# A change to a kernel

A Trainium2 kernel in raw Bass. Each change is traced through the code before it is run; then its result is given, and at the end why.

## The inputs

The reference program's inputs, by name, type and shape:

~~~text
L0_attn_x: float32 [4, 1024, 256]
L0_attn_qkv_w: float32 [256, 768]
L0_attn_qkv_b: float32 [768]
L0_attn_gate_w: float32 [256, 256]
L0_attn_gate_b: float32 [256]
L0_attn_ln_g: float32 [256]
L0_attn_ln_b: float32 [256]
L0_ffn_w_q: float32 [256, 512]
L0_ffn_w_k: float32 [256, 512]
L0_ffn_w_gate: float32 [256, 64]
L0_ffn_value_experts: float32 [8, 8, 256, 64]
L0_ffn_output_experts: float32 [8, 8, 64, 256]
L1_attn_Wq: float32 [256, 256]
L1_attn_bq: float32 [256]
L1_attn_Wk: float32 [256, 256]
L1_attn_bk: float32 [256]
L1_attn_Wv: float32 [256, 256]
L1_attn_bv: float32 [256]
L1_attn_Wo: float32 [256, 256]
L1_attn_bo: float32 [256]
L1_attn_dp_w1: float32 [256, 128]
L1_attn_dp_b1: float32 [128]
L1_attn_ln_g: float32 [128]
L1_attn_ln_b: float32 [128]
L1_attn_dp_w2: float32 [128, 1]
L1_attn_dp_b2: float32 [1]
L1_attn_g_w1: float32 [1, 16]
L1_attn_g_b1: float32 [16]
L1_attn_g_w2: float32 [16, 1]
L1_attn_g_b2: float32 [1]
L1_ffn_w1_w: float32 [1024, 256]
L1_ffn_w1_s: float32 [1024]
L1_ffn_w2_w: float32 [1024, 256]
L1_ffn_w2_s: float32 [1024]
L1_ffn_h1_w: float32 [1024, 1024]
L1_ffn_h1_s: float32 [1024]
L1_ffn_h2_w: float32 [1024, 1024]
L1_ffn_h2_s: float32 [1024]
L1_ffn_w3_w: float32 [256, 1024]
L1_ffn_w3_s: float32 [256]
~~~

## The kernel

This version passes the check below. Parts that the changes do not touch are left out, as marked.

~~~python
from collections import namedtuple
from contextlib import ExitStack
import numpy as np
import concourse.bass as bass
from concourse import mybir
ALU = mybir.AluOpType
ACT = mybir.ActivationFunctionType
F32 = mybir.dt.float32
F32R = mybir.dt.float32r
BF16 = mybir.dt.bfloat16
AX_X = mybir.AxisListType.X
P = 128
D = 256
KC = D // P
SEQS = 4
T = 1024
NT = T // P
HALF = 512
NH = T // HALF
EPS = 1e-5
DEN_EPS = 1e-6
H0, DH0, NE = 8, 64, 8
SCALE0 = DH0 ** -0.5
H1, DH1 = 16, 16
SCALE1 = DH1 ** -0.5
G1 = 4
HPART = P // 2
HID = 1024
HC = HID // P
class Memory:
    def __init__(self, nc, ctx):
        def sb(name, shape, dt=F32):
            return ctx.enter_context(nc.sbuf_tensor("sb_" + name, shape, dt))
        self.ps = ctx.enter_context(nc.psum_tensor("sums", [P, 8 * HALF], F32))
        self.x = sb("x", [P, NT, D])
        self.nx = sb("nx", [P, NT, D])
        self.stats, self.moments = sb("stats", [P, NT, 6]), sb("moments", [P, NT, 2])
        self.sd, self.rstd, self.eps = sb("sd", [P, NT]), sb("rstd", [P, NT]), sb("eps", [P, 1])
        self.ident, self.ident16 = sb("ident", [P, P]), sb("ident16", [P, P], BF16)
        self.mask_kq, self.mask_qk = sb("mask_kq", [P, P], BF16), sb("mask_qk", [P, P], BF16)
        self.weights_copy, self.weights_copied, self.weights_given = None, None, []
        self.misfit = sb("misfit", [P, 1])
def bank(ps, n, lo=0, hi=HALF, rows=slice(0, P)):
    return ps[rows, n * HALF + lo:n * HALF + hi]
def halves(lo, hi):
    return [(max(lo, h * HALF), min(hi, (h + 1) * HALF)) for h in range(NH) if max(lo, h * HALF) < min(hi, (h + 1) * HALF)]
# ... lines 47 to 53 left out
def signals(nc, ctx, stage, names):
    return namedtuple(stage, names)(*(ctx.enter_context(nc.semaphore(f"{stage}_{n}")) for n in names.split()))
# ... lines 56 to 71 left out
        last = dve.bn_stats(m.stats[:, t, :], m.nx[:, t, :])
# ... lines 73 to 75 left out
        last = dve.bn_aggr(m.moments[:, t, :], m.stats[:, t, :])
# ... lines 77 to 127 left out
def copy_weights(sp, m):
    at = 0
    for given in m.weights_given:
        _p, c, n = given.shape
        sp.dma_start(m.weights_copy[:, at:at + c * n], given.rearrange("p c n -> p (c n)")).then_inc(m.weights_copied, 16)
        at += c * n
# ... lines 134 to 142 left out
def entry_copy(act, m, s, xT, affine=None):
    for t in range(NT):
# ... lines 145 to 149 left out
        else:
            last = act.copy(xT[:, :, t * P:(t + 1) * P],
# ... lines 152 to 160 left out
PASS1 = ("x_in transposed xT_ready gate_mm qk_mm v_mm gate_read half_gate k_gated min_ready relu_ready exp_ready v_read qkT_ready "
         "score_mm score_copied masked out_mm den rden y_ready")
def layer1(nc, ctx, m, I, src, dst):
    sb = lambda name, shape, dt=F32: ctx.enter_context(nc.sbuf_tensor("l1_" + name, shape, dt))
# ... lines 165 to 175 left out
    ld = signals(nc, ctx, "l1_load", "consts made masks weights ones hb")
# ... lines 177 to 180 left out
    def load(sp):
        for tile, name in ((m.ident[:, :], "ident"), (m.x[:, 0, 0:P], "mask_kq"), (m.x[:, 1, 0:P], "mask_qk")):
            sp.dma_start(tile, I[name]).then_inc(ld.consts, 16)
        pairs = [(wqkv, "wqkv"), (wgate, "wgate"), (bqkv, "bqkv"), (bgate, "bgate"), (bv, "bv"), (lng, "lng"), (lnb, "lnb")]
        for tile, name in pairs:
            sp.dma_start(tile[:], I[name]).then_inc(ld.weights, 16)
        sp.wait_ge(ld.weights, 16 * len(pairs))
# ... lines 188 to 191 left out
    def by_pool(pool):
        pool.memset(v[:, :, D:D + 2], 1.0).then_inc(ld.ones, 1)
        pool.wait_ge(ld.consts, 48)
        pool.tensor_copy(m.ident16[:, :], m.ident[:, :]).then_inc(ld.masks, 1)
        pool.tensor_copy(m.mask_kq[:, :], m.x[:, 0, 0:P]).then_inc(ld.masks, 1)
        pool.tensor_copy(m.mask_qk[:, :], m.x[:, 1, 0:P]).then_inc(ld.masks, 1)
        pool.wait_ge(ld.weights, 16 * 7)
# ... lines 199 to 206 left out
    with nc.Block() as block:
# ... lines 208 to 220 left out
        def _(pe):
# ... lines 222 to 236 left out
            for b, s in enumerate(passes):
# ... lines 238 to 257 left out
                for k in range(NT + 1):
                    if k < NT:
# ... lines 260 to 267 left out
                        last.then_inc(s.score_mm, 1)
                    if k >= 1:
                        t = k - 1
                        pe.wait_ge(s.masked, t + 1)
# ... lines 272 to 281 left out
        def _(act):
# ... lines 283 to 290 left out
            for b, s in enumerate(passes):
                for g in range(NG):
# ... lines 293 to 296 left out
                    for j in (2 * g, 2 * g + 1):
                        act.wait_ge(s.min_ready, j + 1)
                        act.activation(neg[:, j, :], neg[:, j, :], ACT.Exp).then_inc(s.exp_ready, 1)
                for k in range(NT):
                    act.wait_ge(s.score_mm, k + 1)
                    act.copy(AT[:, k, k * P:T], bank(m.ps, score_bank(k), k * P, T)).then_inc(s.score_copied, 1)
# ... lines 303 to 346 left out
        def _(pool):
            for b, s in enumerate(passes):
                for j in range(2 * NG):
                    n, c = divmod(j // 2, KC)
                    pool.wait_ge(s.exp_ready, j + 1)
# ... lines 352 to 354 left out
                for k in range(NT):
                    pool.wait_ge(s.score_copied, k + 1)
                    diag = AT[:, k, k * P:(k + 1) * P]
                    pool.affine_select(out=diag, in_=diag, compare_op=ALU.is_ge, fill=0.0, base=0, pattern=[[1, P]],
                                       channel_multiplier=-1).then_inc(s.masked, 1)
# ... lines 360 to 367 left out
ATTN2 = ("qk_mm qk_hi qk_parts max_mm max_read row_ready even_carried odd_carried score_mm exp_ready pv_mm o_read "
# ... lines 369 to 372 left out
def layer2(nc, ctx, m, I, src, dst):
    sb = lambda name, shape, dt=F32: ctx.enter_context(nc.sbuf_tensor("l2_" + name, shape, dt))
# ... lines 375 to 385 left out
    RK, RT = 4, 4
    kst, qst = sb("kst", [P, RK, T], F32R), sb("qst", [P, RK, T], F32R)
    krow, qrow = sb("krow", [P, RK, T], F32R), sb("qrow", [P, RK, T], F32R)
# ... lines 389 to 393 left out
    olo0 = kst[:, 0:2, :].rearrange("p a (e d) -> p (a e) d", d=D)
    quarters = lambda x: x.rearrange("p a (r n) -> p (a r) n", n=HALF)
    rhi, rlo = quarters(qst[:, 0:2, :]), quarters(qrow[:, 0:2, :])
# ... lines 397 to 405 left out
    prob = m.nx[:, :, :].rearrange("p (a t) d -> p a (t d)", a=2)
    xhi, xlo = qst[:, 2:4, :], qrow[:, 2:4, :]
    by_row = lambda x: x.rearrange("p a (c n) -> p a c n", c=KC)
    vhi, vlo = by_row(kst[:, 2:4, :]), by_row(krow[:, 2:4, :])
# ... lines 410 to 412 left out
    MASKS, AHEAD = 3, 3
# ... lines 414 to 421 left out
    ld = signals(nc, ctx, "l2_load", "weights ones sel")
# ... lines 423 to 430 left out
    def load(sp):
        pairs = [(wq, "wq2"), (wk, "wk2"), (wg, "wg2"), (prio, "prio"), (pick, "pick")]
        for tile, name in pairs:
            sp.dma_start(tile[:], I[name]).then_inc(ld.weights, 16)
        for h in range(2):
            sp.dma_start(ve[:, h, :, :], I["ve2"][:, :, h]).then_inc(ld.weights, 16)
        sp.wait_ge(ld.weights, 16 * (len(pairs) + 2))
# ... lines 438 to 444 left out
    def entry_take(act, t):
        act.wait_ge(s4.transposed, t + 1)
        act.copy(xT[:, :, t * P:(t + 1) * P], bank(m.ps, ENTRY, 0, D).rearrange("p (c q) -> p c q", c=KC)).then_inc(s4.xT_ready, 1)
# ... lines 448 to 474 left out
    def x_hi(act, t):
        cols = slice(t * P, (t + 1) * P)
        act.wait_ge(s4.xT_ready, t + 1)
        act.copy(xhi[:, :, cols], xT[:, :, cols]).then_inc(s1.x_hi, 1)
# ... lines 479 to 482 left out
    def first_value_hi(act):
        act.copy(vhi[:, 0, :, :], ve[:, 0, :, :]).then_inc(s1.ve_hi, 1)
    def first_value_lo(dve, c):
        if c == 0:
            dve.wait_ge(s1.ve_hi, 1)
        part = dve.tensor_tensor(vlo[:, 0, c, :], ve[:, 0, c, :], vhi[:, 0, c, :].bitcast(F32), ALU.subtract)
        if c == KC - 1:
            part.then_inc(s1.ve_lo, 1)
    def by_tensor(pe):
        for t in range(NT):
            entry_turn(pe, t)
        pe.wait_ge(ld.weights, 16 * 7)
# ... lines 495 to 504 left out
    def by_scalar(act):
# ... lines 506 to 510 left out
        act.wait_ge(ld.weights, 16 * 7)
        first_value_hi(act)
    def by_pool(pool):
# ... lines 514 to 516 left out
        pool.wait_ge(ld.weights, 16 * 7)
# ... lines 518 to 520 left out
    def warm(pe, at, times):
        for _ in range(times):
            pe.matmul(bank(m.ps, at), sel[:, 0, :], sel[:, 0:HALF // P, :], start=True, stop=True)
# ... lines 524 to 534 left out
    def route_hi(act, i):
# ... lines 536 to 538 left out
        act.copy(rhi[:, i % RT, :], routed[:, i % RT, :]).then_inc(s3.routed_hi, 1)
# ... lines 540 to 555 left out
    def hi_parts(act, c, j):
# ... lines 557 to 559 left out
        for odd in (0, 1):
            got, slot = bank(m.ps, PROJ, 0, HALF, half(odd)), (2 * c + odd) % RK
            if kind == "k":
                act.copy(kst[half(odd), slot, cols], got)
                last = act.copy(krow[half(0), slot, cols], got)
            else:
                for to in (0, 1):
                    last = act.copy(qst[half(to), slot, cols], got)
        last.then_inc(s2.qk_hi, 1)
    def lo_parts(dve, c, j):
# ... lines 570 to 572 left out
        for odd in (0, 1):
            got, slot = bank(m.ps, PROJ, 0, HALF, half(odd)), (2 * c + odd) % RK
            if kind == "k":
                last = dve.tensor_tensor(kst[half(1 - odd), slot, cols], got, kst[half(odd), slot, cols].bitcast(F32), ALU.subtract)
            else:
                last = dve.tensor_tensor(qrow[half(0), slot, cols], got, qst[half(odd), slot, cols].bitcast(F32), ALU.subtract)
# ... lines 579 to 581 left out
    def values():
# ... lines 583 to 592 left out
        with nc.Block() as block:
# ... lines 594 to 629 left out
            def _(act):
                def expert_hi(h):
# ... lines 632 to 634 left out
                    act.copy(vhi[:, h % 2, :, :], ve[:, h % 2, :, :]).then_inc(s.ve_hi, 1)
                def take_gates(n):
                    act.wait_ge(s.gates_turned, n + 1)
                    act.copy(gmT[:, n * HALF:(n + 1) * HALF], bank(m.ps, PROJ)).then_inc(s.gmT_ready, 1)
# ... lines 639 to 647 left out
            def _(dve):
                tiles = lambda x: x.rearrange("p (t n) -> p t n", t=NT)
                for n, (h, t) in enumerate(order):
# ... lines 651 to 654 left out
                    at = (t * H0 + h) * NE
                    dve.tensor_tensor(by_key(vm[:, n % VM, :]), by_key(bank(m.ps, n % RING)),
                                      gm[:, at:at + NE].unsqueeze(1).to_broadcast([P, DH0, NE]), ALU.mult).then_inc(s.value_masked, 1)
# ... lines 658 to 690 left out
    def attention(own, b):
        sb = lambda name, shape, dt=F32: own.enter_context(nc.sbuf_tensor(f"l2b_{name}_{b}", shape, dt))
# ... lines 693 to 697 left out
        through = lambda k: sum(kk <= k for kk, _lo, _hi in units)
# ... lines 699 to 703 left out
        has = lambda h: 0 <= h < H0
# ... lines 705 to 715 left out
        MAX, PV = 3, 5
# ... lines 717 to 720 left out
        with nc.Block() as block:
            @block.sync
            def _(sp):
# ... lines 724 to 731 left out
                for h in range(H0):
                    if h >= 2:
                        sp.wait_ge(carried[h % 2], carried_to(h - 2))
                    if h >= RK:
                        sp.wait_ge(s.score_mm, U * (h - RK + 1))
                    for k in range(NT):
                        t = NT - 1 - k
                        sp.wait_ge(s.max_read, NT * h + k + 1)
# ... lines 740 to 745 left out
                        if over >= 0 and k == ROW_OUT:
                            sp.wait_ge(s.o_read, over + 1)
# ... lines 748 to 758 left out
            def _(pe):
                def maxima(h, k):
# ... lines 761 to 766 left out
                    if h and k <= NT // 2:
                        pe.wait_ge(s.max_read, NT * h + k)
                    elif k >= 2:
                        pe.wait_ge(s.max_read, NT * h + k - 1)
                    for lo, hi in halves(0, (t + 1) * P):
                        pe.matmul(bank(m.ps, max_bank(h, k), lo, hi), qst[:, h % RK, t * P:(t + 1) * P], kst[:, h % RK, lo:hi],
                                  start=True, stop=True)
                    pe.matmul(bank(m.ps, max_bank(h, k), t * P, (t + 1) * P), m.ident16[:, :], m.mask_qk[:, :],
                              start=False, stop=True, skip_group_check=True).then_inc(s.max_mm, 1)
                def scores(h, k):
                    for n, (kk, lo, hi) in enumerate(units, U * h):
# ... lines 778 to 783 left out
                        if n >= 3:
                            pe.wait_ge(s.exp_ready, n - 2)
                        out, at = bank(m.ps, n % 3, 0, hi - lo), slice(k * P, (k + 1) * P)
                        pe.matmul(out, kst[:, h % RK, at], qst[:, h % RK, lo:hi], start=True, stop=False)
                        if lo == k * P:
                            pe.matmul(bank(m.ps, n % 3, 0, P), m.ident16[:, :], m.mask_kq[:, :], start=False, stop=False)
                        pe.matmul(out, krow[0:ROWS, h % RK, at], qrow[0:ROWS, h % RK, lo:hi], start=False,
                                  stop=True).then_inc(s.score_mm, 1)
                def weighted(h, k):
                    pe.wait_ge(s.exp_ready, U * h + through(k))
                    if k == 0 and h:
                        pe.wait_ge(s.o_read, h)
                    for lo, hi in halves(k * P, T):
                        last = pe.matmul(bank(m.ps, PV, lo, hi), vx[:, k, h // 2, DH0 * (h % 2):DH0 * (h % 2) + P], prob[:, k % 2, lo:hi], start=(k == 0),
                                         stop=True, skip_group_check=True)
                    last.then_inc(s.pv_mm, 1)
                for x in ticks:
# ... lines 801 to 813 left out
                    if x in MASK_AT:
                        pe.wait_ge(s.max_read, NT * H0)
                        mask(pe, MASK_AT[x])
            @block.scalar
            def _(act):
                def exps(h, k):
                    for n, (kk, lo, hi) in enumerate(units, U * h):
                        if kk != k:
                            continue
                        act.wait_ge(s.score_mm, n + 1)
                        if NT * h + k >= 2:
                            act.wait_ge(s.pv_mm, NT * h + k - 1)
                        act.activation(prob[:, k % 2, lo:hi], bank(m.ps, n % 3, 0, hi - lo), ACT.Exp,
                                       scale=SCALE0).then_inc(s.exp_ready, 1)
                def head_out(h):
                    act.wait_ge(s.pv_mm, NT * (h + 1))
                    if h >= 2:
                        act.wait_ge(s.o_ready, h - 1)
                    act.copy(od[:, h % 2, :], bank(m.ps, PV, 0, T)).then_inc(s.o_read, 1)
                for x in ticks:
# ... lines 834 to 840 left out
                    if x in SPLIT_HI:
                        es = slice(SPLIT_HI[x] * EH, (SPLIT_HI[x] + 1) * EH)
                        act.wait_ge(s.oe_in, 16)
                        act.copy(ohi0[:, es, :], oe[:, es, :]).then_inc(s3.oe_hi, 1)
# ... lines 845 to 848 left out
            def _(dve):
                for x in ticks:
                    h1, k1 = peaked_in(x)
                    if has(h1):
                        t = NT - 1 - k1
                        dve.wait_ge(s.max_mm, NT * h1 + k1 + 1)
                        dve.reduce_max(mx[:, h1, t:t + 1], bank(m.ps, max_bank(h1, k1), 0, (t + 1) * P), AX_X).then_inc(s.max_read, 1)
# ... lines 856 to 864 left out
                    if x in SPLIT_LO:
                        es = slice(SPLIT_LO[x] * EH, (SPLIT_LO[x] + 1) * EH)
                        dve.wait_ge(s3.oe_hi, SPLIT_LO[x] + 1)
                        dve.wait_ge(s.score_mm, U * (H0 - 2))
# ... lines 869 to 873 left out
            def _(pool):
                clear(pool, s1)
                clear(pool, s4)
                pool.memset(krow[DH0:ROWS, :, :].bitcast(F32), -1.0).then_inc(s.row_ready, 1)
# ... lines 878 to 897 left out
    def output_experts(own, b):
        sb = lambda name, shape, dt=F32: own.enter_context(nc.sbuf_tensor(f"l2c_{name}_{b}", shape, dt))
        ohi1 = krow[:, 0:2, :].rearrange("p a (e d) -> p (a e) d", d=D)
        olo1_first, olo1 = (x[:, RK - 1, :].rearrange("p (e d) -> p e d", d=D) for x in (kst, krow))
# ... lines 902 to 916 left out
        with nc.Block() as block:
# ... lines 918 to 948 left out
            def _(act):
                def expert_hi(c, j):
# ... lines 951 to 954 left out
                    act.copy(ohi_of(c, es), oe[:, es, :]).then_inc(s.oe_hi, 1)
# ... lines 956 to 971 left out
            def _(dve):
# ... lines 973 to 979 left out
                for i in range(AHEAD, len(blocks)):
# ... lines 981 to 988 left out
                    if i in stats_at:
                        part = stats_at[i]
                        if part == 0:
                            dve.wait_ge(sf.nx_in, 16)
                        for t in range(2 * part, 2 * part + 2):
# ... lines 994 to 1020 left out
            def _(pe):
                for i in range(AHEAD, len(blocks) + AHEAD):
# ... lines 1023 to 1031 left out
                    for j in range(HALF // P):
                        t, cols = n * (HALF // P) + j, slice(j * P, (j + 1) * P)
                        for r, w in ((rhi, ohi_of), (rhi, olo_of), (rlo, ohi_of)):
                            last = pe.matmul(m.ps[:, t * D:(t + 1) * D], r[:, k % RT, cols], w(c, expert(e))[:, 0, :],
                                             start=(c == e == 0 and t % 2 == 0 and r is rhi and w is ohi_of),
                                             stop=(c == H0 // 2 - 1 and e == NE - 1 and r is rlo), skip_group_check=True)
# ... lines 1038 to 1040 left out
                        entry_turn(pe, turn_at[i])
                    if i == LOGITS_AT:
                        gate_logits(pe)
    for b in range(SEQS):
        values()
        with ExitStack() as own:
            attention(own, b)
        with ExitStack() as own:
            output_experts(own, b)
    with nc.Block() as block:
        @block.sync
        def _(sp):
            sp.wait_ge(st.y_out, STORED)
        @block.vector
        def _(dve):
            dve.reduce_max(m.misfit[:, :], worst[:, :], AX_X)
# ... lines 1057 to 1063 stand in the diff
    GROUPS = H1 // G1
    R = 4 * DH1
    HPC = P // R
    QC = H1 // HPC
    HF = 128
    GF = 16
    wq, wk, wv, wo = sb("wq", [P, KC, D]), sb("wk", [P, KC, D]), sb("wv", [P, KC, D]), sb("wo", [P, KC, D])
    bq, bk, bv, bo = sb("bq", [P, KC]), sb("bk", [P, KC]), sb("bv", [P, D]), sb("bo", [P, D])
    w1 = sb("w1", [P, KC, HF])
    hv = sb("hv", [P, 4, HF])
    gv = sb("gv", [P, 3, GF])
    b2 = sb("b2", [P, 2])
# ... lines 1076 to 1082 stand in the diff
    s0 = signals(nc, ctx, "l3_first", FETCH)
    s1 = signals(nc, ctx, "l3_proj", PROJ3)
    s2 = signals(nc, ctx, "l3_attn", ATTN3)
    s3 = signals(nc, ctx, "l3_out", OUT3)
    sf = signals(nc, ctx, "l3_next", FETCH)
# ... lines 1088 to 1094 stand in the diff
                     (given_mask, "rowmask3")]
            for tile, name in pairs:
                sp.dma_start(tile[:], I[name]).then_inc(ld.weights, 16)
            sp.dma_start(given[:, :], I["select3"]).then_inc(ld.weights, 16)
            sp.wait_ge(ld.weights, 16 * (len(pairs) + 1))
        def by_pool(pool):
            pool.memset(vx[:, :, :, :], 1.0).then_inc(ld.ones, 1)
        def by_scalar(act):
# ... lines 1103 to 1110 stand in the diff
        xT = sb("xT", [P, KC, T])
        RZ = 4
        z, zhi, zlo = sb("z", [P, RZ, HALF]), sb("zhi", [P, RZ, HALF], F32R), sb("zlo", [P, RZ, HALF], F32R)
        v = sb("v", [P, NT, D])
        h = sb("h", [P, NT, HF])
        g = sb("g", [P, NT, GF])
        st, mom, sd, r = sb("st", [P, NT, 6]), sb("mom", [P, NT, 2]), sb("sd", [P, NT]), sb("r", [P, NT])
        drift, gate = sb("drift", [P, NT]), sb("gate", [P, NT])
        items = [(c, n, kind) for c in range(KC) for n in range(NH) for kind in (0, 1)]
        VECTOR_FROM = 3
        by_vector = lambda j: j % 2 == 1 and j // 2 >= VECTOR_FROM
        vectors_to = lambda j: sum(by_vector(jj) for jj in range(j + 1))
        scalars_to = lambda j: j + 1 - vectors_to(j)
        PROJ, HIDDEN, VALUE, WARM = 6, 4, 4, 8
        GELU_AFTER, G_GELU_AFTER, TANH_AFTER = 1, 2, 3
        def spread(j):
            c, n, kind = items[j // 2]
            at, first = 2 * (j % 2), 4 * c + 2 * (j % 2)
            return (m.ps[:, at * HALF:(at + 2) * HALF].rearrange("p (a n) -> p a n", a=2),
                    (kst if kind else qst)[:, first:first + 2, n * HALF:(n + 1) * HALF])
        s = s1
        with nc.Block() as block:
            @block.tensor
            def _(pe):
                entry_transpose(pe, m, s)
                for t in range(NT):
                    pe.wait_ge(s.xT_ready, t + 1)
                    for c in range(KC):
                        last = pe.matmul(bank(m.ps, HIDDEN, t * HF, (t + 1) * HF), xT[:, c, t * P:(t + 1) * P], w1[:, c, :],
# ... lines 1140 to 1151 left out
                for i, (c, n, kind) in enumerate(items):
# ... lines 1153 to 1155 left out
                    for j in (2 * i, 2 * i + 1):
# ... lines 1157 to 1160 left out
                        for a in range(2):
                            r = 2 * (j % 2) + a
                            pe.matmul(bank(m.ps, r), select[:, kind, 0, r, :], zhi[:, i % RZ, :], start=True, stop=False)
                            last = pe.matmul(bank(m.ps, r), select[:, kind, 1, r, :], zlo[:, i % RZ, :], start=False, stop=True)
# ... lines 1165 to 1174 left out
                for _ in range(WARM):
                    pe.matmul(bank(m.ps, PROJ), select[:, 0, 0, 0, :], select[:, 0, 0, :, :], start=True, stop=True)
            @block.scalar
            def _(act):
# ... lines 1179 to 1192 left out
                for i in range(len(items)):
                    if i + 2 < len(items):
                        split(i + 2)
                    for j in (2 * i, 2 * i + 1):
                        if not by_vector(j):
                            act.wait_ge(s.stack_mm, j + 1)
                            got, to = spread(j)
                            if items[i][2]:
                                act.activation(to, got, ACT.Identity, bias=krow[:, 0:1]).then_inc(s.act_stacked, 1)
                            else:
                                act.copy(to, got).then_inc(s.act_stacked, 1)
# ... lines 1204 to 1209 left out
                    if i == TANH_AFTER:
                        act.wait_ge(s.gate_in, 1)
                        act.activation(gate[:, :], drift[:, :], ACT.Tanh, bias=b2[:, 1:2]).then_inc(s.gate_ready, 1)
# ... lines 1213 to 1222 left out
            def _(dve):
                step = Chain(dve, s.chain)
                over_t = lambda row, w: row.unsqueeze(1).to_broadcast([P, NT, w])
                over_f = lambda col, w: col.unsqueeze(2).to_broadcast([P, NT, w])
                def stack(i):
# ... lines 1228 to 1230 left out
                    if items[i][2]:
                        dve.tensor_scalar(to, got, krow[:, 0:1], None, ALU.add).then_inc(s.dve_stacked, 1)
# ... lines 1233 to 1242 left out
                step(dve.tensor_tensor(h[:, :, :], bank(m.ps, HIDDEN, 0, NT * HF).rearrange("p (t f) -> p t f", t=NT),
                                       over_t(hv[:, 0, :], HF), ALU.add))
# ... lines 1245 to 1253 left out
                step(dve.tensor_tensor(h[:, :, :], h[:, :, :], over_t(hv[:, 1, :], HF), ALU.mult))
                dve.tensor_tensor(h[:, :, :], h[:, :, :], over_t(hv[:, 2, :], HF), ALU.add).then_inc(s.hn_ready, 1)
# ... lines 1256 to 1258 left out
                step(dve.tensor_tensor(h[:, :, :], h[:, :, :], over_t(hv[:, 3, :], HF), ALU.mult))
                step(dve.tensor_reduce(drift[:, :], h[:, :, :], AX_X, ALU.add))
                step(dve.tensor_scalar(drift[:, :], drift[:, :], b2[:, 0:1], None, ALU.add))
                step(dve.tensor_tensor(g[:, :, :], over_f(drift[:, :], GF), over_t(gv[:, 0, :], GF), ALU.mult))
                dve.tensor_tensor(g[:, :, :], g[:, :, :], over_t(gv[:, 1, :], GF), ALU.add).then_inc(s.g_ready, 1)
                value(2)
                dve.wait_ge(s.g_gelu, 1)
                step(dve.tensor_tensor(g[:, :, :], g[:, :, :], over_t(gv[:, 2, :], GF), ALU.mult))
# ... lines 1267 to 1271 left out
                        dve.wait_ge(s.gate_ready, 1)
                        for t in range(VECTOR_FROM):
                            gated(t)
                    gated(i)
    def attention(own, oraw, b):
        sb = lambda name, shape, dt=F32: own.enter_context(nc.sbuf_tensor(f"l3b_{name}_{b}", shape, dt))
        s = s2
        TPH = HALF // P
        LAG, AHEAD, RB, WARM, CARRIES, RP = 2, 4, 5, 2, 8, 4
        peak = sb("peak", [P, RP, 2, TPH], F32R)
        low, high = sb("low", [P, 2, 2, TPH]), sb("high", [P, 2, 2, TPH])
        prob = sb("prob", [P, RB, 2, 2, HALF])
        chunks = [(0, 0), (1, 0), *((g, 1) for g in range(GROUPS)), (2, 0), (3, 0)]
        subs = [(2 * g + j, n) for g, n in chunks for j in range(2)]
        keys = [[0, 3, 1, 2], [0, 7, 1, 6, 2, 5, 3, 4]]
        steps = [(c, k) for c, (g, n) in enumerate(chunks) for k in keys[n]]
# ... lines 1288 to 1293 stand in the diff
        shifted = (s.even_shifted, s.odd_shifted)
        scored = [0]
        for c, k in steps:
            lo, hi = span(c, k)
            scored.append(scored[-1] + 2 * (hi - lo))
        peaked = [0]
        for _u, _t, lo, hi in tiles:
            peaked.append(peaked[-1] + hi - lo)
        first_pair = last_tile(1) + 1 + AHEAD
        begun = lambda c: scored[steps.index((c, 0))]
        needed = lambda c: peaked[min(last_tile(2 * c + 1) + 1 + AHEAD, len(tiles))]
        corners = [(0, peaked[first_pair]), (begun(2), needed(2)), (begun(3), needed(3)), (begun(5), needed(5)), (begun(6), needed(6)),
                   (begun(7), peaked[-1])]
        def wanted(x):
            for (x0, y0), (x1, y1) in zip(corners, corners[1:]):
                if x <= x1:
                    return y0 + (y1 - y0) * (x - x0) / (x1 - x0)
            return peaked[-1]
        tiles_to = [min(max(first_pair, sum(v < wanted(x) for v in peaked)), len(tiles)) for x in scored]
        finish_in = {steps.index((c, keys[n][-1])): c for c, (g, n) in enumerate(chunks)}
        SCORE, PV, MAX = 3, 3, 4
        def rows(a):
            return slice(R * a, R * a + R)
        def max_pair(i):
            return m.ps[:, (MAX + 2 * (i % 2)) * HALF:(MAX + 2 * (i % 2) + 2) * HALF].rearrange("p (a n) -> p a n", a=2)
        with nc.Block() as block:
            @block.sync
            def _(sp):
                for u, (p, n) in enumerate(subs):
                    if u >= 2:
                        sp.wait_ge(shifted[u % 2], carried(u - 2))
                    for j in range(TPH):
                        if n:
                            sp.wait_ge(s.combined, combined_to(u, j))
                        else:
                            sp.wait_ge(s.max_read, last_tile(u) - TPH + j + 2)
                        at = n * HALF + j * P
                        for a in range(2):
                            sp.dma_start(qst[R * a + R // 2:R * a + R // 2 + 1, p, at:at + P].bitcast(F32),
                                         peak[:, u % RP, a, j:j + 1].bitcast(F32)).then_inc(shifted[u % 2], 16)
                fetch_load(sp, m, sf, src[(b + 1) % SEQS])
            @block.tensor
            def _(pe):
                def maxima_part(i, a):
                    u, t, lo, hi = tiles[i]
                    p, n = subs[u]
                    if i >= 2:
                        pe.wait_ge(s.max_read, i - 1)
                    at = MAX + 2 * (i % 2) + a
# ... lines 1343 to 1352 stand in the diff
                    p, n = subs[2 * c + j]
                    lo, hi = span(c, k)
                    part = 4 * i + 2 * j + a
# ... lines 1356 to 1374 stand in the diff
                        last = pe.matmul(bank(m.ps, PV, lo - n * HALF, hi - n * HALF, slice(32 * h, 32 * h + 32)),
                                         vx[:, k, G1 * g + h, :], prob[:, i % RB, h // 2, h % 2, 0:hi - lo],
                                         start=(k == 0), stop=True, skip_group_check=True)
                    last.then_inc(s.pv_mm, 1)
                def maxima(i, a):
                    last = maxima_part(i, 1 - a)
                    if a == 0:
                        return
                    last.then_inc(s.max_mm, 1)
                def warm(at, a):
                    pe.matmul(bank(m.ps, at), select[rows(a), 0, 0, 0, :], select[rows(a), 0, 0, :, :], start=True, stop=True)
                for i in range(tiles_to[0]):
                    for a in range(2):
                        maxima(i, a)
                    for _ in range(WARM):
                        for a in range(2):
                            warm(a, a)
                for i in range(len(steps)):
                    now = list(range(tiles_to[i], tiles_to[i + 1]))
                    share = (now[:(len(now) + 1) // 2], now[(len(now) + 1) // 2:])
                    for j in range(2):
                        for a in range(2):
# ... lines 1397 to 1399 left out
                            elif i > steps.index((len(chunks) - 1, 0)):
# ... lines 1401 to 1406 left out
                for i in range(len(steps) - LAG, len(steps)):
                    weighted(i)
            @block.scalar
            def _(act):
                def out(c):
                    g, n = chunks[c]
                    act.wait_ge(s.pv_mm, steps.index((c, keys[n][-1])) + 1)
                    act.copy(oraw[:, g, n * HALF:(n + 1) * HALF], bank(m.ps, PV)).then_inc(s.o_read, 1)
                for i, (c, k) in enumerate(steps):
# ... lines 1416 to 1418 left out
                    for j in range(2):
                        for a in range(2):
                            part = 4 * i + 2 * j + a
                            act.wait_ge(s.score_mm, part + 1)
                            if i >= RB:
                                act.wait_ge(s.pv_mm, i - RB + 1)
                            act.activation(prob[:, i % RB, j, a, 0:hi - lo], bank(m.ps, part % SCORE, 0, hi - lo), ACT.Exp,
                                           scale=SCALE1).then_inc(s.exp_ready, 1)
                out(len(chunks) - 1)
            @block.vector
            def _(dve):
                for i, (u, t, lo, hi) in enumerate(tiles):
                    p, n = subs[u]
                    out = (peak[:, u % RP] if n == 0 else (low if lo == 0 else high)[:, u % 2])[:, :, t % TPH]
                    if n == 0 and u >= RP:
                        dve.wait_ge(shifted[u % 2], carried(u - RP))
                    dve.wait_ge(s.max_mm, i + 1)
                    dve.reduce_max(out, max_pair(i)[:, :, 0:hi - lo], AX_X).then_inc(s.max_read, 1)
                    joined = slice(0, TPH - 1) if t % TPH == TPH - 2 else slice(TPH - 1, TPH)
                    if n and hi == (t + 1) * P and t % TPH >= TPH - 2:
                        dve.wait_ge(s.max_read, i + 1)
                        if u >= RP:
                            dve.wait_ge(shifted[u % 2], carried(u - RP))
                        dve.tensor_tensor(peak[:, u % RP, :, joined], low[:, u % 2, :, joined], high[:, u % 2, :, joined],
                                          ALU.max).then_inc(s.combined, 1)
                fetch_stats(dve, m, sf)
# ... lines 1445 to 1450 stand in the diff
        rden = sb("rden", [P, 2, H1])
        o = sb("o", [P, 2, D])
        oT = sb("oT", [P, 2, KC, P])
        s = s3
        with nc.Block() as block:
            @block.tensor
            def _(pe):
                for step in range(NT + 2):
                    if step < NT:
                        t = step
                        if t >= 2:
                            pe.wait_ge(s.o_ready, t - 1)
                        for g in range(GROUPS):
                            last = pe.transpose(bank(m.ps, t % 2, g * P, (g + 1) * P), oraw[:, g, t * P:(t + 1) * P], m.ident[:, :])
                        last.then_inc(s.turned, 1)
# ... lines 1466 to 1483 left out
            def _(act):
                fetch_sd(act, m, sf)
                for t in range(NT):
# ... lines 1487 to 1489 left out
                    act.copy(oT[:, t % 2, :, :], bank(m.ps, 2 + t % 2, 0, D).rearrange("p (c q) -> p c q", c=KC)).then_inc(s.oT_ready, 1)
# ... lines 1491 to 1519 left out
    for b in range(SEQS):
        with ExitStack() as own:
            projections(own, b)
        with ExitStack() as own:
            oraw = own.enter_context(nc.sbuf_tensor(f"l3_oraw_{b}", [P, GROUPS, T], F32))
# ... lines 1525 to 1534 left out
def layer4(nc, ctx, m, I, src, dst):
    sb = lambda name, shape, dt=F32: ctx.enter_context(nc.sbuf_tensor("l4_" + name, shape, dt))
    weights = [sb(name, [P, c, n], F32R) for name, c, n in WEIGHTS4]
    w1, w2, h1, h2, w3 = weights
# ... lines 1539 to 1544 left out
    RT, RB, OUTS = 3, 6, HALF // P
# ... lines 1546 to 1551 left out
    ld = signals(nc, ctx, "l4_load", LOAD4)
# ... lines 1553 to 1556 left out
    def at(n, stage, o):
# ... lines 1558 to 1567 left out
    with nc.Block() as block:
        @block.tensor
        def _(pe):
# ... lines 1571 to 1588 left out
            def wait_free(i):
                n, r = divmod(i - RB, per_n)
# ... lines 1591 to 1594 left out
            def run(passes):
                def product(i, w, kc, o, hi, lo, ready=None):
                    if i >= RB:
                        wait_free(i)
                    for c in range(kc):
                        if ready is not None:
                            pe.wait_ge(*split_done(ready + c))
                        for part in (hi, lo):
                            last = passes(bank(m.ps, i % RB), w[:, c, o * P:(o + 1) * P], part(c), c == 0 and part is hi,
                                          c == kc - 1 and part is lo)
# ... lines 1605 to 1607 left out
                for n in range(UNITS):
                    x = n % 2
                    pe.wait_ge(s.xT_ready, OUTS * (n + 1))
                    for o in range(HC):
                        for j, w in enumerate((w1, w2)):
                            product(at(n, 0, o) + j, w, KC, o, lambda c: xhi[:, x, c, :], lambda c: xlo[:, x, c, :])
                    for stage, w in ((1, h1), (2, h2)):
                        u = slot(n, stage - 1)
                        pe.wait_ge((ld.h1_in, ld.h2_in)[stage - 1], 16)
                        for o in range(HC):
                            product(at(n, stage, o), w, HC, o, lambda c: uhi[:, u, c, :], lambda c: ulo[:, u, c, :],
# ... lines 1619 to 1623 left out
                    for j in range(OUTS):
# ... lines 1625 to 1629 left out
                        for c in range(HC):
                            if j == 0:
                                pe.wait_ge(*split_done(chunk(n, 2, c)))
                            for part in (uhi, ulo):
                                last = passes(bank(m.ps, OUT + t % 2, 0, D), part[:, u, c, j * P:(j + 1) * P], w3[:, c, :],
                                              c == 0 and part is uhi, c == HC - 1 and part is ulo)
# ... lines 1636 to 1641 left out
        def _(act):
# ... lines 1643 to 1646 left out
            def next_hi(n, j):
                act.wait_ge(s.transposed, OUTS * n + j + 1)
                act.copy(xhi[:, n % 2, :, j * P:(j + 1) * P],
                         bank(m.ps, OUT + j % 2, 0, D).rearrange("p (c q) -> p c q", c=KC)).then_inc(s.x_hi, 1)
            def hi_part(n, stage, o, ready, count):
                act.wait_ge(ready, count)
                k = chunk(n, stage, o)
                act.copy(uhi[:, slot(n, stage), o, :], made[:, k % RT, :]).then_inc(s.hi_ready, 1)
# ... lines 1655 to 1658 left out
            for n in range(UNITS):
                for o in range(HC + 1):
                    if o < HC:
                        i, k = at(n, 0, o), HC * n + o
# ... lines 1663 to 1665 left out
                        act.activation(sil[:, k % 2, :], bank(m.ps, i % RB), ACT.Silu,
# ... lines 1667 to 1675 left out
                for stage in (1, 2):
                    for o in range(HC):
                        i, k = at(n, stage, o), chunk(n, stage, o)
                        act.wait_ge(s.mm, i + 1)
                        act.wait_ge(*split_done(k - RT))
                        act.activation(made[:, k % RT, :], bank(m.ps, i % RB), ACT.Gelu,
# ... lines 1682 to 1689 left out
        def _(dve):
# ... lines 1691 to 1747 left out
            for n in range(UNITS):
                for o in range(HC):
                    i, k = at(n, 0, o) + 1, chunk(n, 0, o)
# ... lines 1751 to 1754 left out
                    dve.scalar_tensor_tensor(made[:, k % RT, :], bank(m.ps, i % RB), scale[:, 1, o:o + 1],
# ... lines 1756 to 1786 left out
        def _(sp):
# ... lines 1788 to 1800 left out
            for weight, come, (_name, c, width) in zip(weights, arrived, WEIGHTS4):
# ... lines 1802 to 1816 left out
def program(nc, I, layers, src, between, out):
    with ExitStack() as ctx:
        sb = lambda name, shape, dt=F32: ctx.enter_context(nc.sbuf_tensor("sb_" + name, shape, dt))
        m = Memory(nc, ctx)
        m.weights_copied = ctx.enter_context(nc.semaphore("weights_copied"))
        m.weights_copy = nc.dram_tensor("weights_copy", (P, sum(c * n for _name, c, n in WEIGHTS4)), F32, kind="Internal").ap()
        m.weights_given = [I[name] for name, _c, _n in WEIGHTS4]
        rows = lambda dram: dram.rearrange("(b t p) d -> b p t d", t=NT, p=P)
        stage = lambda k: rows(between[k * SEQS * T:, :])
        for layer, here, there in zip(layers, [rows(src)] + [stage(k) for k in range(3)], [stage(k) for k in range(3)] + [rows(out)]):
            with ExitStack() as own:
                used = layer(nc, own, m, I, here, there)
# ... lines 1829 to 1833 left out
def lay(w):
    return w.reshape(w.shape[0] // P, P, -1).transpose(1, 0, 2)
def by_partition(v):
    return v.reshape(-1, P).T
def to_all(v):
    return np.broadcast_to(v.reshape(1, -1), (P, v.size))
def constants():
    k, q = np.meshgrid(np.arange(P), np.arange(P), indexing="ij")
    hidden = np.float32(-2.0 ** 100)
    return {
        "ident": np.eye(P, dtype=np.float32), "mask_kq": np.where(q < k, hidden, np.float32(0.0)),
        "mask_qk": np.where(k < q, hidden, np.float32(0.0)),
    }
# ... lines 1847 to 1852 left out
def layout2(i):
    pick = np.zeros((P, H0 // 2, NE, 2), np.float32)
# ... lines 1855 to 1858 left out
    ve = i["L0_ffn_value_experts"].transpose(2, 1, 3, 0)
    oe = i["L0_ffn_output_experts"].reshape(NE, H0 // 2, P, D).transpose(2, 1, 0, 3)
    return {
        "wq2": lay(i["L0_ffn_w_q"]), "wk2": lay(i["L0_ffn_w_k"]), "wg2": lay(i["L0_ffn_w_gate"]),
        "ve2": lay(ve.reshape(D, -1)).reshape(P, KC, H0, NE * DH0), "oe2": oe,
        "prio": to_all(np.arange(NE, 0, -1, dtype=np.float32)),
        "pick": pick.reshape(P, -1),
    }
def layout3(i):
    out = np.arange(P)
    copy = out % (4 * DH1) // DH1
    select = np.zeros((P, 2, 2, 4, P), np.float32)
    for r in range(4):
        source = (2 * r + out // (4 * DH1)) * DH1 + out % DH1
        for kind, lo in ((0, copy == 1), (1, copy == 3)):
            used = copy != 2
# ... lines 1875 to 1885 stand in the diff
        "bv3": to_all(i["L1_attn_bv"]), "bo3": to_all(i["L1_attn_bo"]), "w13": lay(i["L1_attn_dp_w1"]),
        "hv3": np.stack([to_all(i["L1_attn_" + n]) for n in ("dp_b1", "ln_g", "ln_b", "dp_w2")], 1),
        "gv3": np.stack([to_all(i["L1_attn_" + n]) for n in ("g_w1", "g_b1", "g_w2")], 1),
        "b23": np.concatenate([to_all(i["L1_attn_dp_b2"]), to_all(i["L1_attn_g_b2"])], 1),
        "select3": select.reshape(P, -1), "krow3": krow, "rowpick3": rowpick, "rowmask3": rowmask,
    }
def layout4(i):
    n = lambda name: i["L1_ffn_" + name]
    return {
        "w14": lay(n("w1_w").T), "w24": lay(n("w2_w").T), "h14": lay(n("h1_w").T), "h24": lay(n("h2_w").T),
        "w34": lay(n("w3_w").T), "scale4": np.stack([by_partition(n(x)) for x in ("w1_s", "w2_s", "h1_s", "h2_s")], 1),
        "s34": to_all(n("w3_s")),
    }
def kernel(**inputs):
    import concourse.bacc as bacc
    from concourse.bass_utils import run_bass_kernel_spmd
    given = {name: np.asarray(a) for name, a in inputs.items()}
    arrays = {"tokens": given["L0_attn_x"].reshape(SEQS * T, D), **constants(), **layout1(given), **layout2(given),
              **layout3(given), **layout4(given)}
    arrays = {name: np.ascontiguousarray(a) for name, a in arrays.items()}
    nc = bacc.Bacc("TRN2", target_bir_lowering=False, num_devices=1)
    I = {name: nc.dram_tensor(name, a.shape, mybir.dt.from_np(a.dtype), kind="ExternalInput").ap() for name, a in arrays.items()}
    between = nc.dram_tensor("between", (3 * SEQS * T, D), F32, kind="Internal").ap()
# ... lines 1909 to 1911 left out
    return got.reshape(SEQS, T, D)
~~~

## The check

Each version is built for the chip and then run in the instruction-level simulator with its race detector on. The run must end, and the outputs must be finite and agree with the reference within bounds. A version can fail by a data race, a semaphore race, a deadlock, NaN or inf, wrong values, a read of memory that it has not written, or a refusal by the build. The simulator fills memory that was never written with NaN and refuses most reads of bytes that still belong to an earlier tile.

## Change 1, to the kernel above

~~~diff
--- before.py
+++ after.py
@@ -1057,7 +1057,7 @@
     return ld, s0, s1, s2, s3, s4, sf, st
 PROJ3 = ("transposed xT_ready x_copied qk_mm z_ready lo_ready stack_mm act_stacked dve_stacked h_mm v_mm v_read chain var_ready sd_ready hn_ready gelu_ready drift_ready "
          "g_ready g_gelu gate_in gate_ready vx_ready")
-ATTN3 = "max_mm max_read combined even_shifted odd_shifted score_mm exp_ready pv_mm o_read"
+ATTN3 = "max_mm max_read combined even_shifted odd_shifted score_mm exp_ready masked pv_mm o_read"
 OUT3 = "bias_added turned rden o_ready turned_back oT_ready out_mm y_ready y_out"
 def layer3(nc, ctx, m, I, src, dst):
     sb = lambda name, shape, dt=F32: ctx.enter_context(nc.sbuf_tensor("l3_" + name, shape, dt))
@@ -1076,7 +1076,7 @@
     select = sb("select", [P, 2, 2, 4, P], F32R)
     krow = sb("krow", [P, 1])
     rowpick = sb("rowpick", [P, 2, P], BF16)
-    rowmask_qk, rowmask_kq = sb("rowmask_qk", [P, 2, P], BF16), sb("rowmask_kq", [P, 2, P], BF16)
+    rowmask = sb("rowmask", [P, 2, P], BF16)
     qst, kst = sb("qst", [P, QC, T], F32R), sb("kst", [P, QC, T], F32R)
     vx = sb("vx", [P, NT, H1, 2 * DH1])
     ld = signals(nc, ctx, "l3_load", "weights ones select")
@@ -1088,7 +1088,7 @@
     with ExitStack() as own:
         given = own.enter_context(nc.sbuf_tensor("l3_select_given", [P, 2 * 2 * 4 * P], F32))
         given_pick = own.enter_context(nc.sbuf_tensor("l3_pick_given", [P, 2, P], F32))
-        given_mask = own.enter_context(nc.sbuf_tensor("l3_mask_given", [P, 2, 2, P], F32))
+        given_mask = own.enter_context(nc.sbuf_tensor("l3_mask_given", [P, 2, P], F32))
         def load(sp):
             pairs = [(wq, "wq3"), (wk, "wk3"), (wv, "wv3"), (wo, "wo3"), (bq, "bq3"), (bk, "bk3"), (bv, "bv3"), (bo, "bo3"),
                      (w1, "w13"), (hv, "hv3"), (gv, "gv3"), (b2, "b23"), (krow, "krow3"), (given_pick, "rowpick3"),
@@ -1103,8 +1103,7 @@
             act.wait_ge(ld.weights, 16 * 16)
             act.copy(select[:, :, :, :, :].rearrange("p a b r n -> p (a b r n)"), given[:, :]).then_inc(ld.select, 1)
             act.copy(rowpick[:, :, :], given_pick[:, :, :]).then_inc(ld.select, 1)
-            act.copy(rowmask_qk[:, :, :], given_mask[:, 0, :, :]).then_inc(ld.select, 1)
-            act.copy(rowmask_kq[:, :, :], given_mask[:, 1, :, :]).then_inc(ld.select, 1)
+            act.copy(rowmask[:, :, :], given_mask[:, :, :]).then_inc(ld.select, 1)
         fetch_first(nc, m, s0, None, load, by_scalar=by_scalar, by_pool=by_pool)
     def projections(own, b):
         sb = lambda name, shape, dt=F32: own.enter_context(nc.sbuf_tensor(f"l3a_{name}_{b}", shape, dt))
@@ -1288,6 +1287,7 @@
         tiles = [(u, t, lo, hi) for u, (p, n) in enumerate(subs) for t in range(TPH * n, TPH * n + TPH)
                  for lo, hi in halves(0, (t + 1) * P)]
         span = lambda c, k: (max(k * P, chunks[c][1] * HALF), (chunks[c][1] + 1) * HALF)
+        diagonal = lambda i: steps[i][1] // TPH == chunks[steps[i][0]][1]
         last_tile = lambda u: max(i for i, tile in enumerate(tiles) if tile[0] == u)
         combined_to = lambda u, j: 2 * sum(subs[uu][1] for uu in range(u)) + (1 if j < TPH - 1 else 2)
         carried = lambda u: 16 * CARRIES * (u // 2 + 1)
@@ -1343,10 +1343,10 @@
                     last = pe.matmul(bank(m.ps, at, 0, hi - lo), qst[rows(a), p, t * P:(t + 1) * P], kst[rows(a), p, lo:hi],
                                      start=True, stop=True)
                     if hi == (t + 1) * P:
-                        pe.matmul(bank(m.ps, at, hi - lo - P, hi - lo), rowpick[rows(a), 0, :], rowmask_qk[rows(a), 0, :],
+                        pe.matmul(bank(m.ps, at, hi - lo - P, hi - lo), rowpick[rows(a), 0, :], rowmask[rows(a), 0, :],
                                   start=False, stop=True, skip_group_check=True)
                         last = pe.matmul(bank(m.ps, at, hi - lo - HPART, hi - lo), rowpick[rows(a), 1, :],
-                                         rowmask_qk[rows(a), 1, HPART:P], start=False, stop=True, skip_group_check=True)
+                                         rowmask[rows(a), 1, HPART:P], start=False, stop=True, skip_group_check=True)
                     return last
                 def scores_part(i, j, a):
                     c, k = steps[i]
@@ -1356,19 +1356,15 @@
                     if part >= SCORE:
                         pe.wait_ge(s.exp_ready, part - SCORE + 1)
                     pe.wait_ge(shifted[j], carried(2 * c + j))
-                    last = pe.matmul(bank(m.ps, part % SCORE, 0, hi - lo), kst[rows(a), p, k * P:(k + 1) * P],
-                                     qst[rows(a), p, lo:hi], start=True, stop=True)
-                    if k // TPH == n:
-                        pe.matmul(bank(m.ps, part % SCORE, 0, HPART), rowpick[rows(a), 0, :], rowmask_kq[rows(a), 0, 0:HPART],
-                                  start=False, stop=True, skip_group_check=True)
-                        last = pe.matmul(bank(m.ps, part % SCORE, 0, P), rowpick[rows(a), 1, :], rowmask_kq[rows(a), 1, :],
-                                         start=False, stop=True, skip_group_check=True)
-                    last.then_inc(s.score_mm, 1)
+                    pe.matmul(bank(m.ps, part % SCORE, 0, hi - lo), kst[rows(a), p, k * P:(k + 1) * P],
+                              qst[rows(a), p, lo:hi], start=True, stop=True).then_inc(s.score_mm, 1)
                 def weighted(i):
                     c, k = steps[i]
                     g, n = chunks[c]
                     lo, hi = span(c, k)
                     pe.wait_ge(s.exp_ready, 4 * i + 4)
+                    if diagonal(i):
+                        pe.wait_ge(s.masked, sum(diagonal(ii) for ii in range(i + 1)))
                     if k == 0 and c:
                         pe.wait_ge(s.o_read, c)
                     for h in range(G1):
@@ -1445,6 +1441,12 @@
             @block.gpsimd
             def _(pool):
                 clear(pool, s1)
+                for i in range(len(steps)):
+                    if diagonal(i):
+                        pool.wait_ge(s.exp_ready, 4 * i + 4)
+                        corner = prob[:, i % RB, :, :, 0:P].rearrange("p j a n -> p (j a) n")
+                        pool.affine_select(out=corner, in_=corner, compare_op=ALU.is_ge, fill=0.0, base=0, pattern=[[0, G1], [1, P]],
+                                           channel_multiplier=-1).then_inc(s.masked, 1)
     def output(own, oraw, b):
         sb = lambda name, shape, dt=F32: own.enter_context(nc.sbuf_tensor(f"l3c_{name}_{b}", shape, dt))
         y = sb("y", [P, NT, D])
@@ -1875,11 +1877,10 @@
             select[source[used], kind, lo[used].astype(int), r, out[used]] = 1.0
     krow = np.where(out % (4 * DH1) == 2 * DH1, np.float32(-1.0), np.float32(0.0)).reshape(P, 1)
     row = np.arange(P) % HPART
-    rowpick, rowmask = np.zeros((P, 2, P), np.float32), np.zeros((P, 2, 2, P), np.float32)
+    rowpick, rowmask = np.zeros((P, 2, P), np.float32), np.zeros((P, 2, P), np.float32)
     for part in range(2):
         rowpick[np.arange(P), part, row + HPART * part] = 1.0
-        rowmask[:, 0, part, :] = constants()["mask_qk"][row + HPART * part, :]
-        rowmask[:, 1, part, :] = constants()["mask_kq"][row + HPART * part, :]
+        rowmask[:, part, :] = constants()["mask_qk"][row + HPART * part, :]
     return {
         "wq3": lay(i["L1_attn_Wq"]), "wk3": lay(i["L1_attn_Wk"]), "wv3": lay(i["L1_attn_Wv"]),
         "wo3": lay(i["L1_attn_Wo"]), "bq3": by_partition(i["L1_attn_bq"]), "bk3": by_partition(i["L1_attn_bk"]),
~~~

### Trace

1. The diff, hunk by hunk.
 - `ATTN3` gains `masked`, one more semaphore in `s2`.
 - `rowmask_qk` and `rowmask_kq` become one `rowmask` [P, 2, P] BF16.
 - `given_mask` shrinks to [P, 2, P].
 - `by_scalar` makes one mask copy instead of two, so `ld.select` gets three increments, not four.
 - `diagonal(i)` is added.
 - `maxima_part` reads `rowmask`.
 - `scores_part` loses two mask matmuls, and `score_mm` moves to the main matmul, banks 0 to 2.
 - `weighted` waits on `masked` for diagonal steps.
 - Pool gets an `affine_select` on `prob` per diagonal step.
 - `layout3` builds a three-dimensional `rowmask`.

2. New semaphore. `s2 = signals(nc, ctx, "l3_attn", ATTN3)` builds every name in the string, so `s.masked` exists under `s = s2`. The names printed for layer 3's `PROJ3`, `ATTN3` and `OUT3` come to a few dozen, against the 256 hardware semaphores on the core, of which some are reserved. Is `masked` zero again for the next sequence? The clear of `s2` is in left-out lines. The printed form `clear(pool, s1)` takes a whole tuple, and `pv_mm` and `exp_ready` need the same reset because their targets restart for each b. A tuple-wide clear takes `masked` with it; the printed lines show nothing against this.

3. Load and masks. The pairs are `wq wk wv wo bq bk bv bo w1 hv gv b2 krow given_pick given_mask`, 15 of them, plus `select3`, giving 16 DMAs. `act.wait_ge(ld.weights, 16 * 16)` still fits. `given_mask` [128, 2, 128] matches the host array `np.zeros((P, 2, P))`. `rowmask[:, part, :] = mask_qk[row + 64*part, :]` assigns [128, 128] into [128, 128]. The ScalarE copy is [128, 2, 128] to [128, 2, 128], so every byte of `rowmask` is written before the attention block.

4. Does something wait for `ld.select` at 4? No printed line waits on it. `fetch_first` is called before `projections`, and its body is left out. The consumers of `select`, `rowpick` and `rowmask` print no wait, so they rest on the end of the loading block. The call passes no count to `fetch_first`. A hidden wait for four is possible but not shown, and the verdict does not rest on it.

5. Maxima masks. With a = 1, `rowpick[64:128, 0, :]` and `rowmask[64:128, 0, :]` start on the same partition. The second matmul uses `rowmask[rows(a), 1, HPART:P]`, 64 columns for the output `hi - lo - 64 : hi - lo`. Its values equal the old index-0 half, so the maximum per query is unchanged.

6. Scores. The main matmul has `start=True, stop=True` and now carries the increment itself. `part % SCORE` with SCORE = 3 is unchanged, and the waits on `exp_ready` and `shifted[j]` remain. No wait went away with the removed block. A semaphore on the matmul fires on its completion, so the Exp reads finished data.

7. Which columns need masking? For chunk (0, 0), step 0 has k = 0, 0 // 4 == 0, and span (0, 512). Keys 0 to 127 face queries 0 to 127 in columns 0:128. Step 1 has k = 3, span (384, 512), width 128, so the corner is the whole written part. For a chunk with n = 1, k = 0 has 0 // 4 = 0, not 1, and all its queries are later than its keys. There k = 7 has span (896, 1024), diagonal and width 128, while k = 4 has span (512, 1024) with its diagonal in columns 0:128. On every diagonal step lo = k*P, so the corner is right and its 128 columns are written by the Exp.

8. Direction of the select. The value is `base + query - partition`, with pattern `[[0, 4], [1, 128]]` and multiplier -1. It keeps query >= key and fills 0.0 elsewhere. The old `mask_kq` hid `q < k`, the same triangle. Layer 1 uses the same signs over its key-by-query `diag`. Step 0 over G1 = 4 repeats the triangle for (j, a). In `prob[:, i % RB, :, :, 0:P]` the steps are 1024 for j and 512 for a, both counts 2, so `(j a)` merges to step 512, count 4. The output shape [128, 4, 128] matches the pattern. The operand is fp32 SBUF, which GpSimd may touch; the Trainium skill's PSUM page forbids it only PSUM.

9. Ordering at the first trip. Pool waits `exp_ready >= 4`, reached after the four Exps of step 0, then writes slot 0 and raises `masked` to 1. `weighted(0)` waits `exp_ready >= 4` and `masked >= 1` before reading slot 0. ScalarE meanwhile writes slots 1 to 4, which are disjoint from it.

10. Ordering on reuse. At i = 5 ScalarE writes slot 0 after `pv_mm >= 1`. That increment sits on the last matmul of `weighted(0)`, behind the `masked` wait, so Exp(5) follows the select of step 0. Middle trip: step 16, chunk (2, 0) or an n = 1 chunk alike, uses the prefix sum over the same `diagonal`, so Pool's count and TensorE's target agree. Totals: four n = 0 chunks give 16 diagonal steps and four n = 1 chunks give 16 of their 32. Step 47 waits for `masked >= 32`, and Pool makes 32 increments.

11. Can the new wait close a cycle? Pool needs only `exp_ready`. Exp(i) needs `pv_mm >= i - 4` and `score_mm`, and `weighted` trails by LAG = 2. Before `weighted(i)`, scores through about i + 2 are already issued, so all Exps of step i can run. No edge leads from Pool back to a later TensorE instruction, and the order is acyclic.

12. Pool neighbours. `clear(pool, s1)` touches the projection semaphores, as before. Consecutive selects use different slots or are separated by `exp_ready` waits that imply `pv_mm`. The GPSIMD page of the Trainium skill warns about reading partitions another core wrote; this select is in place, partition to same partition.

13. Values. A future key's score is now exponentiated unmasked, less the maximum over past keys. Could it become inf? With `SCALE1` = 0.25 the raw excess would have to pass about 350 over a 16-wide head. Printed lines give no weight magnitudes; the projections follow normalisation, so such an excess looks unlikely. A finite large value is replaced by the select, not multiplied by zero, so no NaN follows either. The denominator comes from the ones in `vx` through the same masked `prob`, so it matches.

14. Weighing. The riskiest new access is Pool's in-place write of `prob`. It is closed before the reader by `pe.wait_ge(s.masked, ...)` and before the next writer by ScalarE's `pv_mm` wait. What remains is overflow in hidden scores and the unseen clear and `ld.select` lines, none shown to fail. The forecast is a pass.

Verdict before the run: it passes the check (chance of passing: 88 in 100).

### Result

The version produced NaN or inf.

~~~text
NonfiniteError: dt.float32@sums_set+1024:[[4096, 128], [1, 512]]_acted has 1 nonfinite elements, 0.00152587890625%
~~~

## Trying a fix

The message reports one nonfinite value among the 128 × 512 results of an activation that read `sums` from element 1024, bank 2. That fits a full-width layer 3 Exp with `part % SCORE == 2`. The peak subtracted through the score rows covers only visible keys, so a hidden score can exceed it. Dropping the two `rowmask_kq` matmuls lets that score reach `ACT.Exp`; above about 355 raw, times `SCALE1` = 0.25, fp32 overflows. Step 13 raised this and dismissed it; the later select is too late. The diagonal corner must be masked before Exp. A peak over hidden keys could underflow visible weights, so Pool's select moves onto raw scores copied to `prob`. Layer 1 exponentiates no scores; layer 2 keeps its mask.

~~~diff
--- before.py
+++ after.py
@@ -1058,5 +1058,5 @@
 PROJ3 = ("transposed xT_ready x_copied qk_mm z_ready lo_ready stack_mm act_stacked dve_stacked h_mm v_mm v_read chain var_ready sd_ready hn_ready gelu_ready drift_ready "
          "g_ready g_gelu gate_in gate_ready vx_ready")
-ATTN3 = "max_mm max_read combined even_shifted odd_shifted score_mm exp_ready masked pv_mm o_read"
+ATTN3 = "max_mm max_read combined even_shifted odd_shifted score_mm raw_ready exp_ready masked pv_mm o_read"
 OUT3 = "bias_added turned rden o_ready turned_back oT_ready out_mm y_ready y_out"
 def layer3(nc, ctx, m, I, src, dst):
@@ -1364,6 +1364,4 @@
                     lo, hi = span(c, k)
                     pe.wait_ge(s.exp_ready, 4 * i + 4)
-                    if diagonal(i):
-                        pe.wait_ge(s.masked, sum(diagonal(ii) for ii in range(i + 1)))
                     if k == 0 and c:
                         pe.wait_ge(s.o_read, c)
@@ -1419,6 +1417,15 @@
                             if i >= RB:
                                 act.wait_ge(s.pv_mm, i - RB + 1)
-                            act.activation(prob[:, i % RB, j, a, 0:hi - lo], bank(m.ps, part % SCORE, 0, hi - lo), ACT.Exp,
-                                           scale=SCALE1).then_inc(s.exp_ready, 1)
+                            if diagonal(i):
+                                corner = prob[:, i % RB, j, a, 0:P]
+                                act.copy(corner, bank(m.ps, part % SCORE, 0, P)).then_inc(s.raw_ready, 1)
+                                if hi - lo > P:
+                                    act.activation(prob[:, i % RB, j, a, P:hi - lo], bank(m.ps, part % SCORE, P, hi - lo), ACT.Exp,
+                                                   scale=SCALE1)
+                                act.wait_ge(s.masked, 4 * sum(diagonal(ii) for ii in range(i)) + 2 * j + a + 1)
+                                act.activation(corner, corner, ACT.Exp, scale=SCALE1).then_inc(s.exp_ready, 1)
+                            else:
+                                act.activation(prob[:, i % RB, j, a, 0:hi - lo], bank(m.ps, part % SCORE, 0, hi - lo), ACT.Exp,
+                                               scale=SCALE1).then_inc(s.exp_ready, 1)
                 out(len(chunks) - 1)
             @block.vector
@@ -1442,10 +1449,10 @@
             def _(pool):
                 clear(pool, s1)
-                for i in range(len(steps)):
-                    if diagonal(i):
-                        pool.wait_ge(s.exp_ready, 4 * i + 4)
-                        corner = prob[:, i % RB, :, :, 0:P].rearrange("p j a n -> p (j a) n")
-                        pool.affine_select(out=corner, in_=corner, compare_op=ALU.is_ge, fill=0.0, base=0, pattern=[[0, G1], [1, P]],
-                                           channel_multiplier=-1).then_inc(s.masked, 1)
+                corners_of = [(i, j, a) for i in range(len(steps)) if diagonal(i) for j in range(2) for a in range(2)]
+                for turn, (i, j, a) in enumerate(corners_of):
+                    pool.wait_ge(s.raw_ready, turn + 1)
+                    corner = prob[:, i % RB, j, a, 0:P]
+                    pool.affine_select(out=corner, in_=corner, compare_op=ALU.is_ge, fill=-2.0 ** 100, base=0, pattern=[[1, P]],
+                                       channel_multiplier=-1).then_inc(s.masked, 1)
     def output(own, oraw, b):
         sb = lambda name, shape, dt=F32: own.enter_context(nc.sbuf_tensor(f"l3c_{name}_{b}", shape, dt))
~~~

Exp now sees -2^100 at every hidden corner score, and the remaining columns hold only visible keys, so no overflow remains. Each corner passes from copy through `raw_ready`, select and `masked` to Exp; both counts end at 128, and Pool waits on nothing later. `exp_ready` follows both Exps of a part, so bank reuse and `weighted` stay ordered. The added semaphore and its unseen clear likely fit. A pass is expected. Chance of passing: 88 in 100.

The patched version passed the check.

The run bears out masking before `Exp`: the patch cures the fault and leaves the two `rowmask_kq` matmuls out; the patched version was not run on a chip. It gives up an overlap and part of the change. ScalarE now waits for Pool inside each diagonal part, with an added copy, and Pool makes four selects per diagonal step instead of one. No other printed place needs mending.

## Why change 1 failed

A maximum bounds an exponent only over the keys it covers. `maxima_part` still applies `mask_qk`. Before the change, the mask was added to the score bank before `score_mm`, so hidden keys entered `Exp` far below zero.

On a chip the inf may be replaced by `fill=0.0` before `weighted` reads it, so harm there is unclear and not run.

The trace in hindsight. Step 13 asked the right question and closed it wrongly: "such an excess looks unlikely". It assumed that inputs after normalisation bound the scores, although it admitted that no weight magnitudes are printed. A query early in the sequence has few allowed keys, so its peak can lie far below a hidden score.

Step 13 also argued that a large value "is replaced by the select". That concerns what `weighted` reads, while the check also covers values on the way; an inf written by `Exp` fails whatever Pool does later. Its "finite large value" assumed the answer. The patched version keeps the select but applies it to raw scores, before they go through `Exp`.

Step 10 calls step 16 "chunk (2, 0) or an n = 1 chunk alike". With the printed `chunks`, step 16 is `(1, 1)` with k = 0, which is not diagonal. The totals of 16 and 16 stand.

To carry over. When a mask moves from before an `Exp` to after it, check that something, such as the subtracted maximum, bounds the hidden scores too. If nothing does, `Exp` can overflow, and a later fill does not stop a check of the intermediate value.
